# AdaLN attention block followed by a top-one routed expert feed-forward

A Trainium2 kernel in raw Bass, and a series of changes to it. Each change is traced through the code, then its result is given.

The kernel walks 32 batches in `over_batches`: four peeled, a loop of two batches per turn, a peeled tail and a drain, with every engine running its own stream of the same schedule. The vector and GPSIMD engines normalise x, the tensor engine projects q, k and v, and `split` cuts q and k into three bf16 parts that the sync engine stores to DRAM and reloads as stacks for the scores. Gated rows of each token are scattered into `table` at places counted per expert in `next_row`, and `over_tiles` then runs the expert feed-forward over tiles of that table. Counting semaphores order the engines, buffers indexed by `p` are double-buffered by batch parity, and `Steps.then` makes an engine wait for its own preceding instruction.

## The inputs

The reference program's inputs, by name, type and shape:

~~~text
L0_attn_x: float32 [32, 256, 128]
L0_attn_w_in: float32 [384, 128]
L0_attn_b_in: float32 [384]
L0_attn_w_out: float32 [128, 128]
L0_attn_b_out: float32 [128]
L0_ffn_router_w: float32 [128, 14]
L0_ffn_w1: float32 [14, 128, 256]
L0_ffn_b1: float32 [14, 256]
L0_ffn_w2: float32 [14, 256, 128]
L0_ffn_b2: float32 [14, 128]
L0_c: float32 [32, 128]
L0_wmod: float32 [128, 768]
~~~

## The kernel

This version passes the check below. Parts that the changes do not touch are left out, as marked.

~~~python
from contextlib import ExitStack
import concourse.bass as bass
from concourse import mybir
from concourse.alu_op_type import AluOpType as ALU
F32 = mybir.dt.float32
BF16 = mybir.dt.bfloat16
I32 = mybir.dt.int32
ACT = mybir.ActivationFunctionType
AX_X = mybir.AxisListType.X
ds = bass.ds
P = 128
D = 128
B = 32
L = 256
LT = L // P
T = B * LT
NTOK = B * L
H = 16
DH = D // H
E = 14
F = 256
FH = F // P
SCALE = float(DH) ** -0.5
EPS = 1e-5
HU = 4
UNITS = LT * H // HU
RING = 3
BUF_OF = [u % RING for u in range(UNITS)]
BACK = [next(k for k in range(1, 2 * UNITS) if BUF_OF[(u - k) % UNITS] == BUF_OF[u]) for u in range(UNITS)]
Q_PART = [0, 1, 2, 0, 1, 0]
K_PART = [0, 0, 0, 1, 1, 2]
COMBOS = len(Q_PART)
ROOM = NTOK + P
PAD_AT = E * ROOM
H2, X2, GW, ID = 0, D, 2 * D, 3 * D
ROW = 3 * D + 1
NO_TOKEN = float(1 << 20)
SLOTS = 8
NT = -(-(T + E - 1) // SLOTS) * SLOTS
W1X = F + FH
X_CHUNKS = [(0, 1), (1, 2), (2, 4), (4, B)]
MODROWS = 5
def need(eng, sem, value):
    if isinstance(value, int) and value <= 0:
        return
    eng.wait_ge(sem, value)
class Steps:
    def __init__(self, eng, sem, held):
        self.eng, self.sem, self.held, self.base, self.n = eng, sem, held, 0, 0
    def then(self, ins, plain=False):
        self.n += 1
        ins.then_inc(self.sem, 1)
        self.eng.wait_ge(self.sem, self.base + self.n)
        if plain:
            self.plain()
    def plain(self):
        self.eng.sem_inc(self.held, 1)
    def enter(self, i, per_turn):
        self.start = self.base + self.n
        self.base, self.n, self.per_turn = self.start + i * per_turn, 0, per_turn
    def leave(self, turns):
        assert self.n == self.per_turn, self.n
        self.base, self.n = self.start + turns * self.per_turn, 0
PEELED = 4
STEPS_POOL = 10
STEPS_DVE = 14
def over_batches(eng, iteration, drain, steps=None, per_turn=0, before_loop=None):
    for b in range(PEELED):
        iteration(b, b % 2)
    turns = (B - PEELED - 4) // 2
    if before_loop:
        before_loop()
    with eng.Fori(0, turns) as i:
        if steps:
            steps.enter(i, per_turn)
        iteration(2 * i + PEELED, 0)
        iteration(2 * i + PEELED + 1, 1)
    if steps:
        steps.leave(turns)
    for b in range(PEELED + 2 * turns, B):
        iteration(b, b % 2)
    drain(B, 0)
def has_tail(b):
    return not (isinstance(b, int) and b < 1)
def has_routing(b):
    return not (isinstance(b, int) and b < 2)
def has_norm(b):
    return not (isinstance(b, int) and b + 3 >= B)
def has_prep(b):
    return not (isinstance(b, int) and b + 2 >= B)
def over_tiles(eng, step, lag, steps=None, per_turn=0):
    for s in range(SLOTS):
        step(s, s, 0)
    turns = NT // SLOTS - 1
    with eng.Fori(0, turns) as i:
        if steps:
            steps.enter(i, per_turn)
        for s in range(SLOTS):
            step(SLOTS * i + SLOTS + s, s, i + 1)
    if steps:
        steps.leave(turns)
    for s in range(lag):
        step(NT + s, s, turns + 1)
def build_adaln_attention_moe(nc, x, w_qkv, b_qk, b_v, w_out, b_out, router_w, w1x, w2, b2, c_t, wmod,
                              ident, before, expert_row, first_row, tile_numbers, token_numbers, out):
    with ExitStack() as ctx:
        def sb(name, shape, dt=F32):
            return ctx.enter_context(nc.sbuf_tensor(name, shape, dt))
        def ps(name, shape, dt=F32):
            return ctx.enter_context(nc.psum_tensor(name, shape, dt))
        def sem(name):
            return ctx.enter_context(nc.semaphore(name))
        def dram(name, shape, dt=F32):
            return nc.dram_tensor(name, shape, dt, kind="Internal").ap()
        mod_rows = dram("mod_rows", (B, MODROWS * D))
        parts_dram = dram("parts_dram", (2, 2, 3, P, L), BF16)
        table = dram("table", (PAD_AT + P, ROW))
        x_tiles = x.rearrange("b (t p) d -> p (b t) d", p=P)
        out_rows = out.rearrange("b l d -> (b l) d")
        ident_s = sb("ident_s", [P, P])
        before_s = sb("before_s", [P, P], BF16)
        ones_s = sb("ones_s", [P, P], BF16)
        w_qkv_s = sb("w_qkv_s", [P, 3, D])
        b_qk_s = sb("b_qk_s", [P, 2])
        b_v_s = sb("b_v_s", [P, D])
        w_out_s = sb("w_out_s", [P, D])
        b_out_s = sb("b_out_s", [B, D])
        router_s = sb("router_s", [P, E])
        w1x_s = sb("w1x_s", [P, E, W1X])
        w2_s = sb("w2_s", [P, E, FH, D])
        b2_s = sb("b2_s", [P, E, D])
        expert_s = sb("expert_s", [P, 3, E])
        c_s = sb("c_s", [P, B])
        silu_s = sb("silu_s", [P, 3, B])
        wmod_s = sb("wmod_s", [P, 6 * D])
        mod_s = sb("mod_s", [B, 6 * D])
        rows_out = sb("rows_out", [B, MODROWS, D])
        mod_tmp = sb("mod_tmp", [B, 3, 2 * D])
        shift_a = sb("shift_a", [P, B])
        scale_a = sb("scale_a", [P, B])
        minus_half = sb("minus_half", [P, LT])
        eps_s = sb("eps_s", [P, LT])
        batch_s = sb("batch_s", [P, LT], I32)
        centred1 = sb("centred1", [P, LT, D])
        centred2 = sb("centred2", [P, LT, D])
        pad_tile = sb("pad_tile", [P, ROW])
        x_s = sb("x_s", [P, T, D])
        v_s = sb("v_s", [P, T, D])
        q_stack = [sb(f"q_stack{p}", [P, H, L], BF16) for p in range(2)]
        k_stack = [sb(f"k_stack{p}", [P, H, L], BF16) for p in range(2)]
        bn1 = sb("bn1", [P, LT, 6])
        mv1 = sb("mv1", [P, LT, 2])
        rstd1 = sb("rstd1", [P, 2, LT])
        xhat1 = sb("xhat1", [P, LT, D])
        h_t = sb("h_t", [P, L])
        qk = sb("qk", [P, 2, L])
        rest = sb("rest", [P, 2, L])
        parts = sb("parts", [P, 2, 2, 3, L], BF16)
        neg_max = sb("neg_max", [P, 2, UNITS * HU])
        exp_sum = sb("exp_sum", [P, 2, LT * H])
        att = sb("att", [P, 2, LT * H])
        mod_b = [sb(f"mod_b{p}", [P, MODROWS, D]) for p in range(2)]
        w_gated = sb("w_gated", [P, D])
        x_bias = sb("x_bias", [P, LT, D])
# ... lines 165 to 191 left out
        def reuse(offset, *shape):
            size = shape[0] if len(shape) == 1 else shape[0] * shape[1]
            part = x_room[:, offset:offset + size]
            return part if len(shape) == 1 else part.rearrange("p (a b) -> p a b", b=shape[1])
# ... lines 196 to 264 left out
        ranked = sem("ranked")
        placed = sem("placed")
        weighted = sem("weighted")
        scattered = [sem("scattered0"), sem("scattered1")]
        map_ready = sem("map_ready")
# ... lines 270 to 272 left out
        x_turned = sem("x_turned")
        x_t_ready = sem("x_t_ready")
        w1_ready = sem("w1_ready")
        hid_done = sem("hid_done")
        hid_ready = sem("hid_ready")
        y_done = sem("y_done")
        out_ready = sem("out_ready")
        out_stored = [sem(f"out_stored{s}") for s in range(SLOTS)]
        LOADS_IN = 14
        SETS = 8
        block = ctx.enter_context(nc.Block())
        @block.sync
        def _(sp):
            steps = Steps(sp, sp_held, sp_held)
            sp.dma_start(c_s[:, :], c_t).then_inc(w_in_loaded, 16)
            sp.dma_start(wmod_s[:, :], wmod).then_inc(w_in_loaded, 16)
            def load_x(n):
                t = slice(LT * X_CHUNKS[n][0], LT * X_CHUNKS[n][1])
                sp.dma_start(x_s[:, t, :], x_tiles[:, t, :]).then_inc(x_loaded[n], 16)
            load_x(0)
            load_x(1)
            sp.dma_start(ident_s[:, :], ident).then_inc(w_in_loaded, 16)
            sp.dma_start(w_qkv_s[:, :, :], w_qkv).then_inc(w_in_loaded, 16)
            sp.dma_start(b_qk_s[:, :], b_qk).then_inc(w_in_loaded, 16)
            sp.dma_start(b_v_s[:, :], b_v.broadcast_to([P, D])).then_inc(w_in_loaded, 16)
            sp.dma_start(w_out_s[:, :], w_out).then_inc(w_in_loaded, 16)
            sp.dma_start(b_out_s[:, :], b_out.broadcast_to([B, D])).then_inc(w_in_loaded, 16)
            sp.dma_start(router_s[:, :], router_w).then_inc(w_in_loaded, 16)
            sp.dma_start(before_s[:, :], before).then_inc(w_in_loaded, 16)
            sp.dma_start(expert_s[:, :, :], expert_row.broadcast_to([P, 3 * E])).then_inc(w_in_loaded, 16)
            sp.dma_start(tile_no[:, :], tile_numbers).then_inc(w_in_loaded, 16)
            sp.dma_start(token_id[:, :], token_numbers).then_inc(w_in_loaded, 16)
            sp.dma_start(next_row[:, :], first_row.broadcast_to([P, E])).then_inc(w_in_loaded, 16)
            load_x(2)
            load_x(3)
            sp.wait_ge(pad_set, 2)
            sp.dma_start(table[PAD_AT:PAD_AT + P, :], pad_tile[:, :]).then_inc(pad_stored, 16)
            sp.wait_ge(mod_ready, 1)
            sp.dma_start(mod_rows, rows_out[:, :, :].rearrange("b r d -> b (r d)")).then_inc(mod_stored, 16)
            def store_parts(b, p):
                sp.wait_ge(parts_ready, b + 1)
                sp.dma_start(parts_dram[p].rearrange("q s r t -> r (q s) t"),
                             parts[:, p].rearrange("r q s t -> r (q s) t")).then_inc(parts_stored, 16)
                sp.wait_ge(parts_stored, 16 * b + 16)
                steps.plain()
            def load_stacks(b, p):
                for n, (qp, kp) in enumerate(zip(Q_PART, K_PART)):
                    r = slice(DH * n, DH * n + DH)
                    sp.dma_start(q_stack[p][r, :, :], parts_dram[p, 0, qp].rearrange("(h d) t -> d h t", d=DH)).then_inc(stacked[p], 16)
                    sp.dma_start(k_stack[p][r, :, :], parts_dram[p, 1, kp].rearrange("(h d) t -> d h t", d=DH)).then_inc(stacked[p], 16)
            sp.wait_ge(consts_set, SETS)
            for b in range(2):
                store_parts(b, b)
                load_stacks(b, b)
            sp.wait_ge(mod_stored, 16)
            sp.dma_start(w1x_s[:, :, :], w1x).then_inc(w_moe_loaded, 16)
            sp.dma_start(w2_s[:, :, :, :], w2).then_inc(w_moe_loaded, 16)
            sp.dma_start(b2_s[:, :, :], b2.broadcast_to([P, E * D])).then_inc(w_moe_loaded, 16)
            def iteration(b, p):
                if has_prep(b):
                    store_parts(b + 2, p)
                need(sp, weighted, b - 1)
                sp.dma_start(mod_b[p][:, :, :], mod_rows[ds(b, 1), :].broadcast_to([P, MODROWS * D])).then_inc(mod_b_loaded[p], 16)
                if has_prep(b):
                    sp.wait_ge(scored, UNITS * b + UNITS)
                    load_stacks(b + 2, p)
            over_batches(sp, iteration, lambda b, p: None)
            sp.wait_ge(scattered[0], 16 * T // 2)
            sp.wait_ge(scattered[1], 16 * T // 2)
            sp.wait_ge(map_ready, 1)
            for e in range(0, E):
                at = sp.value_load(end_row[0:1, e:e + 1], min_val=e * ROOM, max_val=e * ROOM + NTOK)
                sp.dma_start(table[ds(at, P), :], pad_tile[:, :]).then_inc(tails_padded, 16)
            sp.wait_ge(tails_padded, 16 * E)
            sp.wait_ge(pad_stored, 16)
            def load(j, s, turn):
                at = sp.value_load(tile_row[0:1, ds(j, 1)], min_val=0, max_val=PAD_AT)
                need(sp, out_stored[s], 16 * turn)
                sp.dma_start(rows_in[s][:, :], table[ds(at, P), :]).then_inc(rows_loaded[s], 16)
            over_tiles(sp, load, 0)
            for s in range(SLOTS):
                sp.wait_ge(out_stored[s], 16 * NT // SLOTS)
        @block.gpsimd
        def _(pool):
            steps = Steps(pool, pool_steps, pool_held)
            pool.memset(ones_s[:, :], 1.0).then_inc(consts_set, 1)
            for p in range(2):
                pool.memset(q_stack[p][:, :, :], 0.0).then_inc(consts_set, 1)
                pool.memset(k_stack[p][:, :, :], 0.0).then_inc(consts_set, 1)
            pool.memset(minus_half[:, :], -0.5).then_inc(consts_set, 1)
            pool.memset(eps_s[:, :], EPS).then_inc(consts_set, 1)
            pool.memset(batch_s[:, :], L).then_inc(consts_set, 1)
            pool.memset(pad_tile[:, 0:ID], 0.0).then_inc(pad_set, 1)
            pool.memset(pad_tile[:, ID:ROW].bitcast(I32), int(NO_TOKEN)).then_inc(pad_set, 1)
            pool.wait_ge(consts_set, SETS)
            def normalise(mv, rstd, centred, src, dst):
                def by_token(v):
                    return v.rearrange("p (t o) -> p t o", o=1).broadcast_to([P, LT, D])
                pool.tensor_tensor(centred[:, :, :], src, mv[:, :, 0:1].broadcast_to([P, LT, D]), ALU.subtract)
                steps.then(pool.tensor_tensor(rstd[:, 0, :], mv[:, :, 1], eps_s[:, :], ALU.add))
                steps.then(pool.tensor_tensor(rstd[:, 1, :], rstd[:, 0, :], minus_half[:, :], ALU.pow))
                return pool.tensor_tensor(dst[:, :, :], centred[:, :, :], by_token(rstd[:, 1, :]), ALU.mult)
            def norm_x(b):
                pool.wait_ge(stats1, b + 1)
                need(pool, xhat1_ready, b)
                need(pool, xhat1_turned, b)
                normalise(mv1, rstd1, centred1, x_s[:, ds(LT * b, LT), :], xhat1).then_inc(xhat1_ready, 1)
            def split(b, p):
                pool.wait_ge(qk_ready, b + 1)
                need(pool, parts_stored, 16 * b - 16)
                steps.plain()
                steps.then(pool.tensor_scalar(parts[:, p, :, 0, :], qk[:, :, :], 1.0, None, ALU.mult))
                steps.then(pool.tensor_tensor(rest[:, :, :], qk[:, :, :], parts[:, p, :, 0, :], ALU.subtract), plain=True)
                steps.then(pool.tensor_scalar(parts[:, p, :, 1, :], rest[:, :, :], 1.0, None, ALU.mult))
                pool.tensor_tensor(parts[:, p, :, 2, :], rest[:, :, :], parts[:, p, :, 1, :], ALU.subtract).then_inc(parts_ready, 1)
            def gate(b, p):
                pool.wait_ge(mod_b_loaded[p], 8 * (b - p) + 16)
                need(pool, stats2, b)
                pool.tensor_tensor(w_gated[:, :], w_out_s[:, :], mod_b[p][:, 0, :], ALU.mult)
                pool.tensor_tensor(x_bias[:, :, :], x_s[:, ds(LT * b, LT), :],
                                   mod_b[p][:, 1:2, :].broadcast_to([P, LT, D]), ALU.add).then_inc(gated, 1)
            def attend(b, p):
                pool.wait_ge(att_ready, b + 1)
                need(pool, opt_turned, b)
                for t in range(LT):
                    last = pool.tensor_tensor(
                        opt[:, t, :].rearrange("p (h d) -> p h d", d=DH),
                        v_s[:, ds(LT * b + t, 1), :].rearrange("p t (h d) -> p (t h) d", d=DH),
                        att[:, 1, t * H:t * H + H].rearrange("p (h o) -> p h o", o=1).broadcast_to([P, H, DH]),
                        ALU.mult)
                last.then_inc(opt_ready, 1)
            def norm_x2(b, p):
# ... lines 405 to 409 left out
                pool.tensor_tensor(rows[p][:, :, H2:H2 + D], h_scaled[:, :, :],
                                   mod_b[p][:, 3:4, :].broadcast_to([P, LT, D]), ALU.add).then_inc(h2_ready, 1)
            def scatter(b, p):
                pool.wait_ge(placed, b + 1)
                pool.tensor_tensor(rows[p][:, :, ID:ROW].bitcast(I32), token_id[:, :].rearrange("p (t o) -> p t o", o=1),
                                   batch_s[:, :].rearrange("p (t o) -> p t o", o=1), ALU.add)
                steps.then(pool.tensor_tensor(token_id[:, :], token_id[:, :], batch_s[:, :], ALU.add), plain=True)
                for t in range(LT):
                    last = pool.tensor_scalar(rows[p][:, t, GW:GW + D], mod_b[p][:, 4, :], weight[:, 1, t:t + 1], None, ALU.mult)
                last.then_inc(weighted, 1)
                pool.wait_ge(weighted, b + 1)
                steps.plain()
                for t in range(LT):
                    pool.indirect_dma_start(table, bass.IndirectOffsetOnAxis(ap=place_i[p][:, t:t + 1], axis=0),
                                            rows[p][:, t, :], None).then_inc(scattered[p], 16)
            pool.wait_ge(w_in_loaded, 16 * LOADS_IN)
            for b in range(2):
                norm_x(b)
                split(b, b)
            norm_x(2)
            def iteration(b, p):
                if has_tail(b):
                    gate(b - 1, 1 - p)
                    attend(b - 1, 1 - p)
                if has_norm(b):
                    norm_x(b + 3)
                if has_routing(b):
                    scatter(b - 2, p)
                if has_tail(b):
                    norm_x2(b - 1, 1 - p)
                if has_prep(b):
                    split(b + 2, p)
            def drain(b, p):
                gate(b - 1, 1 - p)
                attend(b - 1, 1 - p)
                scatter(b - 2, p)
                norm_x2(b - 1, 1 - p)
                scatter(b - 1, 1 - p)
            over_batches(pool, iteration, drain, steps, 2 * STEPS_POOL)
            def store(j, s, turn):
                pool.wait_ge(out_ready, j + 1)
                steps.plain()
                pool.indirect_dma_start(out_rows, bass.IndirectOffsetOnAxis(ap=rows_in[s][:, ID:ROW].bitcast(I32), axis=0),
                                        out_s[s][:, :], None, bounds_check=NTOK - 1, oob_is_err=False).then_inc(out_stored[s], 16)
            over_tiles(pool, store, 0)
        @block.scalar
        def _(act):
            act.wait_ge(w_in_loaded, 16 * LOADS_IN)
            act.activation(silu_s[:, 0, :], c_s[:, :], ACT.Exp, scale=-1.0).then_inc(exp_c, 1)
            def iteration(b, p):
                for u in range(UNITS):
                    act.wait_ge(maxed, UNITS * b + u + 1)
                    buf = scores[:, BUF_OF[u], :]
                    for k in range(HU):
                        n = u * HU + k
                        last = act.activation(buf[:, k * L:k * L + L], buf[:, k * L:k * L + L], ACT.Exp,
                                              bias=neg_max[:, p, n:n + 1], accum_out=exp_sum[:, p, n:n + 1])
                    last.then_inc(exped, 1)
                    if u == 3 and has_routing(b):
                        router_exp(b - 2)
            def router_exp(b):
                act.wait_ge(below_ready, b + 1)
                act.activation(exp_l[:, :, :], below[:, :, :], ACT.Exp).then_inc(expl_ready, 1)
            def drain(b, p):
                router_exp(b - 2)
                router_exp(b - 1)
            over_batches(act, iteration, drain)
            def gelu(j, s, turn):
                if isinstance(j, int) and j < 1:
                    return
                m = (s - 1) % 2
                act.wait_ge(hid_done, j)
                need(act, y_done, j - 2)
                for f in range(FH):
                    last = act.activation(hid[:, m, f, :], hidden[m][:, f * P:f * P + P], ACT.Gelu,
                                          bias=w1_e[:, m, F + f:F + f + 1])
                last.then_inc(hid_ready, 1)
            over_tiles(act, gelu, 1)
        @block.tensor
        def _(pe):
            pe.wait_ge(silu_done, 1)
            pe.wait_ge(w_in_loaded, 16 * LOADS_IN)
            silu = silu_s[:, 2, :]
            for n in range(2):
# ... lines 494 to 497 left out
            def turn_x(b):
                pe.wait_ge(xhat1_ready, b + 1)
                need(pe, v_ready, b)
                need(pe, stats2, b - 3)
                for t in range(LT):
                    last = pe.transpose(xhat_v[:, t * P:t * P + P], xhat1[:, t, :], ident_s[:, :])
                last.then_inc(xhat1_turned, 1)
            def project_v(b):
                pe.wait_ge(h_ready, b + 1)
                for t in range(LT):
                    last = pe.matmul(xhat_v[:, t * P:t * P + P], h_t[:, t * P:t * P + P], w_qkv_s[:, 2, :], start=True, stop=True)
                last.then_inc(v_done, 1)
            def project_qk(b):
                need(pe, placed, b - 3)
                need(pe, qk_ready, b)
                for n in range(2):
                    last = pe.matmul(side_b[:, n * L:n * L + L], w_qkv_s[:, n, :], h_t[:, :], start=True, stop=True)
                last.then_inc(qk_done, 1)
# ... lines 516 to 525 left out
            def turn_opt(b, ahead):
                pe.wait_ge(opt_ready, b + 1)
                need(pe, stats2, b)
                pe.wait_ge(v_ready, ahead)
                for t in range(LT):
                    last = pe.transpose(opt_pr[:, t * P:t * P + P], opt[:, t, :], ident_s[:, :])
                last.then_inc(opt_turned, 1)
            def project_out(b):
                pe.wait_ge(opt_t_ready, b + 1)
                pe.wait_ge(gated, b + 1)
                for t in range(LT):
                    last = pe.matmul(opt_pr[:, t * P:t * P + P], opt_t[:, t * P:t * P + P], w_gated[:, :], start=True, stop=True)
                last.then_inc(projected, 1)
            def turn_h2(b, p, ahead):
                pe.wait_ge(h2_ready, b + 1)
                need(pe, placed, b)
                pe.wait_ge(qk_ready, ahead)
                for t in range(LT):
                    last = pe.transpose(h2_turn[:, t * P:t * P + P], rows[p][:, t, H2:H2 + D], ident_s[:, :])
                last.then_inc(h2_turned, 1)
            def route(b):
                pe.wait_ge(h2_t_ready, b + 1)
                for t in range(LT):
                    last = pe.matmul(logit_p[:, t * E:t * E + E], h2_t[:, t * P:t * P + P], router_s[:, :], start=True, stop=True)
                last.then_inc(logits_done, 1)
            def rank(b):
                pe.wait_ge(hot_ready, b + 1)
                pe.matmul(rank_p[:, 0:E], before_s[:, :], one_hot_b[:, 0, :], start=True, stop=True)
                pe.matmul(rank_p[:, E:2 * E], before_s[:, :], one_hot_b[:, 1, :], start=True, stop=False)
                pe.matmul(rank_p[:, E:2 * E], ones_s[:, :], one_hot_b[:, 0, :], start=False, stop=True)
                pe.matmul(total_p, ones_s[:, :], one_hot_b[:, 0, :], start=True, stop=False)
                pe.matmul(total_p, ones_s[:, :], one_hot_b[:, 1, :], start=False, stop=True).then_inc(ranked, 1)
            pe.wait_ge(w_in_loaded, 16 * LOADS_IN)
            pe.wait_ge(mod_ready, 1)
            for b in range(2):
# ... lines 561 to 563 left out
            def up_to(b):
                return min(b, B) if isinstance(b, int) else b
            def iteration(b, p):
                score(b, p, 0)
                if has_prep(b):
                    turn_x(b + 2)
                if has_routing(b):
                    turn_h2(b - 2, p, up_to(b + 2))
                score(b, p, 1)
                if has_routing(b):
                    route(b - 2)
                score(b, p, 2)
                if has_prep(b):
                    project_v(b + 2)
                score(b, p, 3)
                if has_routing(b):
                    rank(b - 2)
                if has_tail(b):
                    turn_opt(b - 1, up_to(b + 3))
                score(b, p, 4)
                if has_prep(b):
                    project_qk(b + 2)
                if has_tail(b):
                    project_out(b - 1)
                score(b, p, 5)
                score(b, p, 6)
                score(b, p, 7)
            def drain(b, p):
                turn_h2(b - 2, p, B)
                route(b - 2)
                rank(b - 2)
                turn_opt(b - 1, B)
                project_out(b - 1)
                turn_h2(b - 1, 1 - p, B)
                route(b - 1)
                rank(b - 1)
# ... lines 600 to 602 left out
            def tile(j, s, turn):
# ... lines 604 to 608 left out
                if not (static and not 0 <= j - 1 < NT):
# ... lines 610 to 613 left out
                    for f in range(FH):
                        last = pe.matmul(hidden[m][:, f * P:f * P + P], w1_e[:, m, f * P:f * P + P], x_t[:, m, :], start=True, stop=True)
                    last.then_inc(hid_done, 1)
                if not (static and not 0 <= j - 2 < NT):
                    m = s % 2
                    e = pe.value_load(tile_expert[0:1, ds(j - 2, 1)], min_val=0, max_val=E - 1)
                    pe.wait_ge(hid_ready, j - 1)
                    need(pe, out_ready, j - 3)
                    for f in range(FH):
                        last = pe.matmul(expert_out[m], hid[:, m, f, :], w2_s[:, ds(e, 1), f, :], start=(f == 0), stop=(f == FH - 1))
                    last.then_inc(y_done, 1)
            over_tiles(pe, tile, 2)
        @block.vector
        def _(dve):
            steps = Steps(dve, dve_steps, dve_held)
            dve.wait_ge(exp_c, 1)
            steps.then(dve.tensor_scalar(silu_s[:, 0, :], silu_s[:, 0, :], 1.0, None, ALU.add))
            steps.then(dve.reciprocal(silu_s[:, 1, :], silu_s[:, 0, :]))
            dve.tensor_tensor(silu_s[:, 2, :], c_s[:, :], silu_s[:, 1, :], ALU.mult).then_inc(silu_done, 1)
            dve.wait_ge(w_in_loaded, 16 * LOADS_IN)
            dve.tensor_scalar(w_qkv_s[:, 0, :], w_qkv_s[:, 0, :], SCALE, None, ALU.mult)
            dve.tensor_scalar(b_qk_s[:, 0:1], b_qk_s[:, 0:1], SCALE, None, ALU.mult)
            dve.wait_ge(mod_done, 1)
            for n in range(2):
                dve.tensor_copy(mod_s[:, n * 3 * D:(n + 1) * 3 * D], scores[0:B, 0, n * 512:n * 512 + 3 * D])
            dve.tensor_copy(shift_a[:, :], scores[:, 1, 0:B])
            steps.then(dve.tensor_scalar(scale_a[:, :], scores[:, 1, 512:512 + B], 1.0, None, ALU.add))
            for n, chunk in enumerate((2, 5)):
                g = mod_s[:, chunk * D:chunk * D + D]
                w = slice(n * D, n * D + D)
                steps.then(dve.tensor_scalar(mod_tmp[:, 0, w], g, 0.0, 2.0, ALU.is_ge, ALU.mult))
                steps.then(dve.tensor_scalar(mod_tmp[:, 1, w], g, -1.0, None, ALU.mult))
                steps.then(dve.tensor_tensor(mod_tmp[:, 2, w], mod_tmp[:, 1, w], g, ALU.max))
                steps.then(dve.tensor_scalar(mod_tmp[:, 1, w], mod_tmp[:, 2, w], 0.25, None, ALU.max))
                steps.then(dve.tensor_scalar(mod_tmp[:, 2, w], mod_tmp[:, 0, w], -1.0, None, ALU.add))
                steps.then(dve.tensor_tensor(rows_out[:, (0, 4)[n], :], mod_tmp[:, 1, w], mod_tmp[:, 2, w], ALU.mult))
            dve.tensor_tensor(rows_out[:, 1, :], rows_out[:, 0, :], b_out_s[:, :], ALU.mult)
            dve.tensor_scalar(rows_out[:, 2, :], mod_s[:, 4 * D:5 * D], 1.0, None, ALU.add)
            dve.tensor_copy(rows_out[:, 3, :], mod_s[:, 3 * D:4 * D]).then_inc(mod_ready, 1)
            def stats(src, bn, mv):
# ... lines 654 to 659 left out
            def stats_x(b, p):
                if isinstance(b, int):
                    dve.wait_ge(x_loaded[next(n for n, c in enumerate(X_CHUNKS) if c[0] <= b < c[1])], 16)
                need(dve, xhat1_ready, b)
                stats(lambda t: x_s[:, ds(LT * b + t, 1), :].rearrange("p t d -> p (t d)"), bn1, mv1).then_inc(stats1, 1)
            def make_h(b):
                dve.wait_ge(xhat1_turned, b + 1)
                dve.tensor_scalar(h_t[:, :], xhat_v, scale_a[:, ds(b, 1)], shift_a[:, ds(b, 1)], ALU.mult, ALU.add).then_inc(h_ready, 1)
            def take_qk(b):
                dve.wait_ge(qk_done, b + 1)
                need(dve, parts_ready, b)
                dve.tensor_tensor(qk[:, :, :], side_b[:, :].rearrange("p (s t) -> p s t", s=2),
                                  b_qk_s[:, :].rearrange("p (s o) -> p s o", o=1).broadcast_to([P, 2, L]), ALU.add).then_inc(qk_ready, 1)
            def take_v(b):
                dve.wait_ge(v_done, b + 1)
                dve.tensor_tensor(v_s[:, ds(LT * b, LT), :], xhat_v.rearrange("p (t d) -> p t d", t=LT),
                                  b_v_s[:, :].rearrange("p (o d) -> p o d", o=1).broadcast_to([P, LT, D]), ALU.add).then_inc(v_ready, 1)
            def row_max(b, p, u):
                dve.wait_ge(scored, UNITS * b + u + 1)
                dve.tensor_reduce(neg_max[:, p, u * HU:u * HU + HU], scores[:, BUF_OF[u], :].rearrange("p (h m) -> p h m", h=HU),
                                  AX_X, ALU.max, negate=True).then_inc(maxed, 1)
            def attention_sums(b, p):
                dve.wait_ge(exped, UNITS * b + UNITS)
                need(dve, opt_ready, b)
                steps.then(dve.reciprocal(att[:, 0, :], exp_sum[:, p, :]))
                dve.tensor_tensor(att[:, 1, :], exp_sum[:, p, :], att[:, 0, :], ALU.mult).then_inc(att_ready, 1)
            def take_opt(b):
                dve.wait_ge(opt_turned, b + 1)
                dve.tensor_copy(opt_t[:, :], opt_pr).then_inc(opt_t_ready, 1)
            def residual(b, p):
                dve.wait_ge(projected, b + 1)
                need(dve, scattered[p], 8 * LT * (b - p))
                steps.then(dve.tensor_tensor(rows[p][:, :, X2:X2 + D], opt_pr.rearrange("p (t d) -> p t d", t=LT), x_bias[:, :, :], ALU.add))
                need(dve, h2_ready, b)
                stats(lambda t: rows[p][:, t, X2:X2 + D], bn2, mv2).then_inc(stats2, 1)
            def take_h2(b):
                dve.wait_ge(h2_turned, b + 1)
                dve.tensor_copy(h2_t[:, :], h2_turn).then_inc(h2_t_ready, 1)
            def bcast(v):
                return v.rearrange("p (t o) -> p t o", o=1).broadcast_to([P, LT, E])
            def per_tile(v):
                return v.rearrange("p (o e) -> p o e", o=1).broadcast_to([P, LT, E])
            def choose(b):
                dve.wait_ge(logits_done, b + 1)
                steps.then(dve.tensor_copy(logit[:, :, :], logit_p.rearrange("p (t e) -> p t e", t=LT)))
                steps.then(dve.tensor_reduce(top[:, :], logit[:, :, :], AX_X, ALU.max))
                dve.tensor_tensor(below[:, :, :], logit[:, :, :], bcast(top[:, :]), ALU.subtract).then_inc(below_ready, 1)
                steps.then(dve.tensor_tensor(is_top[:, :, :], logit[:, :, :], bcast(top[:, :]), ALU.is_equal))
                steps.then(dve.tensor_tensor(place[:, 0], is_top[:, :, :], per_tile(expert_s[:, 0, :]), ALU.mult))
# ... lines 709 to 711 left out
            def find_place(b, p):
                dve.wait_ge(expl_ready, b + 1)
                steps.then(dve.tensor_reduce(weight[:, 0, :], exp_l[:, :, :], AX_X, ALU.add))
                need(dve, weighted, b)
                dve.reciprocal(weight[:, 1, :], weight[:, 0, :])
                dve.wait_ge(ranked, b + 1)
                steps.then(dve.tensor_tensor(place[:, 0], rank_p.rearrange("p (t e) -> p t e", t=LT), per_tile(next_row[:, :]), ALU.add))
                steps.then(dve.tensor_tensor(place[:, 1], place[:, 0], one_hot[:, :, :], ALU.mult))
                steps.then(dve.tensor_reduce(place_f[:, :], place[:, 1], AX_X, ALU.add))
                dve.tensor_tensor(next_row[:, :], next_row[:, :], total_p, ALU.add)
                dve.tensor_copy(place_i[p][:, :], place_f[:, :]).then_inc(placed, 1)
            for b in range(2):
                stats_x(b, b)
# ... lines 725 to 727 left out
            stats_x(2, 0)
            def iteration(b, p):
                row_max(b, p, 0)
                if has_prep(b):
                    make_h(b + 2)
                row_max(b, p, 1)
                if has_tail(b):
                    attention_sums(b - 1, 1 - p)
                if has_routing(b):
                    take_h2(b - 2)
                row_max(b, p, 2)
                if has_routing(b):
                    choose(b - 2)
                row_max(b, p, 3)
                if has_prep(b):
                    take_v(b + 2)
                if has_norm(b):
                    stats_x(b + 3, 1 - p)
                row_max(b, p, 4)
                if has_routing(b):
                    find_place(b - 2, p)
                if has_tail(b):
                    take_opt(b - 1)
                row_max(b, p, 5)
                if has_prep(b):
                    take_qk(b + 2)
                if has_tail(b):
                    residual(b - 1, 1 - p)
                row_max(b, p, 6)
                row_max(b, p, 7)
            def drain(b, p):
                attention_sums(b - 1, 1 - p)
                take_h2(b - 2)
                choose(b - 2)
                find_place(b - 2, p)
                take_opt(b - 1)
                residual(b - 1, 1 - p)
                take_h2(b - 1)
                choose(b - 1)
                find_place(b - 1, 1 - p)
            over_batches(dve, iteration, drain, steps, 2 * STEPS_DVE, lambda: dve.wait_ge(x_loaded[3], 16))
            first_e = expert_s[:, 2, :]
            dve.wait_ge(placed, B)
            steps.then(dve.tensor_tensor(count_f[:, 0, :], next_row[:, :], first_e, ALU.subtract))
            steps.then(dve.tensor_scalar(count_f[:, 1, :], count_f[:, 0, :], float(P - 1), None, ALU.add))
            steps.then(dve.tensor_copy(count_i[:, 0, :], count_f[:, 1, :]))
            steps.then(dve.tensor_scalar(count_i[:, 1, :], count_i[:, 0, :], P.bit_length() - 1, None, ALU.arith_shift_right))
            steps.then(dve.tensor_copy(count_f[:, 2, :], count_i[:, 1, :]))
            at, shift = 2, 1
            while shift < E:
                to = {2: 3, 3: 4, 4: 3}[at]
                dve.tensor_copy(count_f[:, to, 0:shift], count_f[:, at, 0:shift])
                steps.then(dve.tensor_tensor(count_f[:, to, shift:E], count_f[:, at, shift:E], count_f[:, at, 0:E - shift], ALU.add))
                at, shift = to, 2 * shift
            upto = count_f[0:1, at, :]
            steps.then(dve.tensor_tensor(count_f[:, 5, :], count_f[:, at, :], count_f[:, 2, :], ALU.subtract))
            from_ = count_f[0:1, 5, :]
            steps.then(dve.tensor_scalar(count_f[:, 6, :], count_f[:, 5, :], -float(P), None, ALU.mult))
            steps.then(dve.tensor_tensor(count_f[:, 7, :], count_f[:, 6, :], first_e, ALU.add))
            dve.tensor_copy(end_row[:, :], next_row[0:1, :])
            tiles = tile_no[:, :].rearrange("p (j o) -> p j o", o=1).broadcast_to([1, NT, E])
            def experts(v):
                return v.rearrange("p (o e) -> p o e", o=1).broadcast_to([1, NT, E])
# ... lines 791 to 806 left out
            def tile(j, s, turn):
                static = isinstance(j, int)
                if not (static and j >= NT):
                    m = s % 2
                    e = dve.value_load(tile_expert[0:1, ds(j, 1)], min_val=0, max_val=E - 1)
                    need(dve, hid_ready, j - 1)
                    dve.tensor_copy(w1_e[:, m, :], w1x_s[:, ds(e, 1), :].rearrange("p o f -> p (o f)")).then_inc(w1_ready, 1)
                    dve.wait_ge(x_turned, j + 1)
                    dve.tensor_copy(x_t[:, m, :], turned[m]).then_inc(x_t_ready, 1)
                if not (static and not 0 <= j - 2 < NT):
                    m, r = s % 2, (s - 2) % SLOTS
                    e = dve.value_load(tile_expert[0:1, ds(j - 2, 1)], min_val=0, max_val=E - 1)
                    dve.wait_ge(y_done, j - 1)
                    steps.then(dve.tensor_tensor(y_s[:, 0, :], expert_out[m], b2_s[:, ds(e, 1), :].rearrange("p o d -> p (o d)"), ALU.add))
                    steps.then(dve.tensor_tensor(y_s[:, 1, :], y_s[:, 0, :], rows_in[r][:, GW:GW + D], ALU.mult))
                    dve.tensor_tensor(out_s[r][:, :], y_s[:, 1, :], rows_in[r][:, X2:X2 + D], ALU.add).then_inc(out_ready, 1)
            over_tiles(dve, tile, 2, steps, 2 * SLOTS)
def _laid_out(inp):
    import ml_dtypes
    import numpy as np
    w_in = inp["L0_attn_w_in"].reshape(H, 3, DH, D)
    b_in = inp["L0_attn_b_in"].reshape(H, 3, DH)
    w1 = inp["L0_ffn_w1"].transpose(1, 0, 2)
    b1 = inp["L0_ffn_b1"].reshape(E, FH, P).transpose(2, 0, 1)
    experts = np.arange(E)
    arrays = {
        "x": inp["L0_attn_x"],
        "w_qkv": w_in.transpose(3, 1, 0, 2).reshape(D, 3, D),
        "b_qk": b_in[:, 0:2].transpose(0, 2, 1).reshape(D, 2),
        "b_v": b_in[:, 2].reshape(1, D),
        "w_out": inp["L0_attn_w_out"].T,
        "b_out": inp["L0_attn_b_out"].reshape(1, D),
        "router_w": inp["L0_ffn_router_w"],
        "w1x": np.concatenate([w1, b1], axis=2),
        "w2": inp["L0_ffn_w2"].reshape(E, FH, P, D).transpose(2, 0, 1, 3),
        "b2": inp["L0_ffn_b2"].reshape(1, E * D),
        "c_t": inp["L0_c"].T,
        "wmod": inp["L0_wmod"],
        "ident": np.eye(P, dtype=np.float32),
        "before": np.triu(np.ones((P, P)), 1).astype(ml_dtypes.bfloat16),
        "expert_row": np.concatenate([E - experts, experts, experts * ROOM]).astype(np.float32).reshape(1, 3 * E),
        "first_row": (experts * ROOM).astype(np.float32).reshape(1, E),
        "tile_numbers": np.arange(NT, dtype=np.float32).reshape(1, NT),
        "token_numbers": np.arange(-L, 0, dtype=np.int32).reshape(LT, P).T,
    }
    return {k: np.ascontiguousarray(v) for k, v in arrays.items()}
def kernel(**inputs):
    import concourse.bacc as _bacc
    import numpy as _np
    from concourse.bass_utils import run_bass_kernel_spmd as _run
    arrays = _laid_out({k: _np.asarray(v) for k, v in inputs.items()})
    nc = _bacc.Bacc("TRN2", target_bir_lowering=False, num_devices=1)
    feeds, args = {}, []
    for name, a in arrays.items():
        feeds[f"in_{name}_dram"] = a
        args.append(nc.dram_tensor(f"in_{name}_dram", a.shape, mybir.dt.from_np(a.dtype), kind="ExternalInput").ap())
    args.append(nc.dram_tensor("out_0_dram", (B, L, D), F32, kind="ExternalOutput").ap())
# ... lines 864 to 867 left out
~~~

## The check

Each version is built for the chip and then run in the instruction-level simulator with its race detector on. The run must end, and the outputs must be finite and agree with the reference within bounds. A version can fail by a data race (a PSUM bank conflict among them), a semaphore race, a deadlock, NaN or inf, wrong values, a read of memory that it has not written, or a refusal by the build. The simulator fills memory that was never written with NaN and refuses most reads of bytes that still belong to an earlier tile.

## Change 1, to the kernel above

~~~diff
--- before.py
+++ after.py
@@ -61,23 +61,22 @@
     def leave(self, turns):
         assert self.n == self.per_turn, self.n
         self.base, self.n = self.start + turns * self.per_turn, 0
-PEELED = 4
 STEPS_POOL = 10
 STEPS_DVE = 14
 def over_batches(eng, iteration, drain, steps=None, per_turn=0, before_loop=None):
-    for b in range(PEELED):
-        iteration(b, b % 2)
-    turns = (B - PEELED - 4) // 2
+    iteration(0, 0)
+    iteration(1, 1)
+    turns = (B - 6) // 2
     if before_loop:
         before_loop()
     with eng.Fori(0, turns) as i:
         if steps:
             steps.enter(i, per_turn)
-        iteration(2 * i + PEELED, 0)
-        iteration(2 * i + PEELED + 1, 1)
+        iteration(2 * i + 2, 0)
+        iteration(2 * i + 3, 1)
     if steps:
         steps.leave(turns)
-    for b in range(PEELED + 2 * turns, B):
+    for b in range(2 + 2 * turns, B):
         iteration(b, b % 2)
     drain(B, 0)
 def has_tail(b):
@@ -767,7 +766,6 @@
                 find_place(b - 1, 1 - p)
             over_batches(dve, iteration, drain, steps, 2 * STEPS_DVE, lambda: dve.wait_ge(x_loaded[3], 16))
             first_e = expert_s[:, 2, :]
-            dve.wait_ge(placed, B)
             steps.then(dve.tensor_tensor(count_f[:, 0, :], next_row[:, :], first_e, ALU.subtract))
             steps.then(dve.tensor_scalar(count_f[:, 1, :], count_f[:, 0, :], float(P - 1), None, ALU.add))
             steps.then(dve.tensor_copy(count_i[:, 0, :], count_f[:, 1, :]))
~~~

The change peels two batches instead of four ahead of the loop in `over_batches`, and deletes the vector engine's wait on `placed` before the expert counts are formed. Two things are to be checked: whether every wait in the loop has a valid and sufficient value at batch 2, and whether the last update of `next_row` has landed before the subtraction into `count_f` reads it.

`turns = (B - 6) // 2` is 13, so the loop takes batches 2 to 27, with 2 batches ahead and 4 behind. At batch 2 `turn_h2(0)` asks `placed` for 0, `find_place(0)` asks `weighted` for 0 and `residual(1)` asks `scattered[1]` for 0, all satisfied at once. `split(4)` asks `parts_stored` for 48, which is the stores of batches 0, 1 and 2. These values are valid and sufficient.

`drain(B, 0)` ends in `find_place(31, 1)`. Its last awaited step is the reduction into `place_f`. Behind it come the add into `next_row`, which raises nothing, and the copy into `place_i[p]`, which raises `placed`. The subtraction into `count_f` follows and reads `next_row` with no wait between.

The Trainium skill, page "VectorE: DVE Perf Modes", says the drain does not make a same-engine read after write safe. It also reports that one intervening vector instruction removed the stale reads it measured, and the `place_i` copy is one, so a chip as measured there is not harmed. The race detector still finds an unordered read.

Verdict: it fails with a data race.

Result: the version failed with a data race.

~~~text
RaceCondition: Single-core race (core 0)
READ(next_row) without proper synchronization with prior op WRITE(next_row) which is DVE instruction #1271, but this READ is only synchronized with DVE instructions through #1270.
Prior Instruction I-4052 : DVE TensorTensor wait:S[dve_steps]>=463 out=[dt.float32@next_row_set:[[14, 128], [1, 14]]] in=[dt.float32@next_row_set:[[14, 128], [1, 14]], dt.float32@side_b_set+320:[[512, 128], [1, 14]]] op=AluOpType.add 
Current Instruction I-4054 : DVE TensorTensor out=[dt.float32@count_f_set:[[112, 128], [1, 14]]] in=[dt.float32@next_row_set:[[14, 128], [1, 14]], dt.float32@expert_s_set+28:[[42, 128], [1, 14]]] op=AluOpType.subtract  update:S[dve_steps]++1
~~~

## Change 2, to the kernel above

~~~diff
--- before.py
+++ after.py
@@ -119,6 +119,7 @@
         out_rows = out.rearrange("b l d -> (b l) d")
         ident_s = sb("ident_s", [P, P])
         before_s = sb("before_s", [P, P], BF16)
+        before_f = sb("before_f", [P, P])
         ones_s = sb("ones_s", [P, P], BF16)
         w_qkv_s = sb("w_qkv_s", [P, 3, D])
         b_qk_s = sb("b_qk_s", [P, 2])
@@ -140,6 +141,7 @@
         scale_a = sb("scale_a", [P, B])
         minus_half = sb("minus_half", [P, LT])
         eps_s = sb("eps_s", [P, LT])
+        zero_s = sb("zero_s", [P, 2])
         batch_s = sb("batch_s", [P, LT], I32)
         centred1 = sb("centred1", [P, LT, D])
         centred2 = sb("centred2", [P, LT, D])
@@ -279,7 +281,7 @@
         out_ready = sem("out_ready")
         out_stored = [sem(f"out_stored{s}") for s in range(SLOTS)]
         LOADS_IN = 14
-        SETS = 8
+        SETS = 9
         block = ctx.enter_context(nc.Block())
         @block.sync
         def _(sp):
@@ -298,7 +300,7 @@
             sp.dma_start(w_out_s[:, :], w_out).then_inc(w_in_loaded, 16)
             sp.dma_start(b_out_s[:, :], b_out.broadcast_to([B, D])).then_inc(w_in_loaded, 16)
             sp.dma_start(router_s[:, :], router_w).then_inc(w_in_loaded, 16)
-            sp.dma_start(before_s[:, :], before).then_inc(w_in_loaded, 16)
+            sp.dma_start(before_f[:, :], before).then_inc(w_in_loaded, 16)
             sp.dma_start(expert_s[:, :, :], expert_row.broadcast_to([P, 3 * E])).then_inc(w_in_loaded, 16)
             sp.dma_start(tile_no[:, :], tile_numbers).then_inc(w_in_loaded, 16)
             sp.dma_start(token_id[:, :], token_numbers).then_inc(w_in_loaded, 16)
@@ -329,10 +331,10 @@
             sp.dma_start(w2_s[:, :, :, :], w2).then_inc(w_moe_loaded, 16)
             sp.dma_start(b2_s[:, :, :], b2.broadcast_to([P, E * D])).then_inc(w_moe_loaded, 16)
             def iteration(b, p):
+                need(sp, weighted, b - 1)
+                sp.dma_start(mod_b[p][:, :, :], mod_rows[ds(b, 1), :].broadcast_to([P, MODROWS * D])).then_inc(mod_b_loaded[p], 16)
                 if has_prep(b):
                     store_parts(b + 2, p)
-                need(sp, weighted, b - 1)
-                sp.dma_start(mod_b[p][:, :, :], mod_rows[ds(b, 1), :].broadcast_to([P, MODROWS * D])).then_inc(mod_b_loaded[p], 16)
                 if has_prep(b):
                     sp.wait_ge(scored, UNITS * b + UNITS)
                     load_stacks(b + 2, p)
@@ -380,10 +382,10 @@
             def split(b, p):
                 pool.wait_ge(qk_ready, b + 1)
                 need(pool, parts_stored, 16 * b - 16)
-                steps.plain()
-                steps.then(pool.tensor_scalar(parts[:, p, :, 0, :], qk[:, :, :], 1.0, None, ALU.mult))
-                steps.then(pool.tensor_tensor(rest[:, :, :], qk[:, :, :], parts[:, p, :, 0, :], ALU.subtract), plain=True)
-                steps.then(pool.tensor_scalar(parts[:, p, :, 1, :], rest[:, :, :], 1.0, None, ALU.mult))
+                zeros = zero_s[:, :].rearrange("p (s o) -> p s o", o=1).broadcast_to([P, 2, L])
+                steps.then(pool.tensor_tensor(parts[:, p, :, 0, :], qk[:, :, :], zeros, ALU.add))
+                steps.then(pool.tensor_tensor(rest[:, :, :], qk[:, :, :], parts[:, p, :, 0, :], ALU.subtract))
+                steps.then(pool.tensor_tensor(parts[:, p, :, 1, :], rest[:, :, :], zeros, ALU.add))
                 pool.tensor_tensor(parts[:, p, :, 2, :], rest[:, :, :], parts[:, p, :, 1, :], ALU.subtract).then_inc(parts_ready, 1)
             def gate(b, p):
                 pool.wait_ge(mod_b_loaded[p], 8 * (b - p) + 16)
@@ -631,6 +633,7 @@
             steps.then(dve.reciprocal(silu_s[:, 1, :], silu_s[:, 0, :]))
             dve.tensor_tensor(silu_s[:, 2, :], c_s[:, :], silu_s[:, 1, :], ALU.mult).then_inc(silu_done, 1)
             dve.wait_ge(w_in_loaded, 16 * LOADS_IN)
+            dve.tensor_copy(before_s[:, :], before_f[:, :])
             dve.tensor_scalar(w_qkv_s[:, 0, :], w_qkv_s[:, 0, :], SCALE, None, ALU.mult)
             dve.tensor_scalar(b_qk_s[:, 0:1], b_qk_s[:, 0:1], SCALE, None, ALU.mult)
             dve.wait_ge(mod_done, 1)
@@ -822,7 +825,6 @@
                     dve.tensor_tensor(out_s[r][:, :], y_s[:, 1, :], rows_in[r][:, X2:X2 + D], ALU.add).then_inc(out_ready, 1)
             over_tiles(dve, tile, 2, steps, 2 * SLOTS)
 def _laid_out(inp):
-    import ml_dtypes
     import numpy as np
     w_in = inp["L0_attn_w_in"].reshape(H, 3, DH, D)
     b_in = inp["L0_attn_b_in"].reshape(H, 3, DH)
@@ -843,7 +845,7 @@
         "c_t": inp["L0_c"].T,
         "wmod": inp["L0_wmod"],
         "ident": np.eye(P, dtype=np.float32),
-        "before": np.triu(np.ones((P, P)), 1).astype(ml_dtypes.bfloat16),
+        "before": np.triu(np.ones((P, P)), 1).astype(np.float32),
         "expert_row": np.concatenate([E - experts, experts, experts * ROOM]).astype(np.float32).reshape(1, 3 * E),
         "first_row": (experts * ROOM).astype(np.float32).reshape(1, E),
         "tile_numbers": np.arange(NT, dtype=np.float32).reshape(1, NT),
~~~

The change loads `before` as float32 and converts it on the vector engine, raises `SETS` to 9, makes `split` add `zero_s`, and moves the `mod_b` load ahead of `store_parts`. Two things are to be checked: whether the increments of `consts_set` reach the `SETS` that its waiters ask for, and whether `zero_s` holds zeros before `split` reads it.

The GPSIMD memsets raise `consts_set` once for `ones_s`, four times for the stacks, and once each for `minus_half`, `eps_s` and `batch_s`: 8 in all. The diff sets `SETS = 9` and adds no increment. Both `pool.wait_ge(consts_set, SETS)` and `sp.wait_ge(consts_set, SETS)` stand at 8 of 9.

The GPSIMD engine stops ahead of `norm_x(0)`, so `xhat1_ready` stays 0 and `turn_x(0)` on the tensor engine waits for 1. `xhat1_turned` stays 0, which holds `make_h(0)`, and with it q, k and the scores. `row_max` gets no `scored`, so the scalar engine's first batch waits for `maxed` at 1. The sync engine stops ahead of `store_parts(0, 0)`, so no stack is loaded. The engine whose memsets feed `consts_set` is itself behind the wait, and every stream is parked.

`zero_s` is a second fault: the diff that introduces it only declares and reads it. `split(0, 0)` lies behind the GPSIMD engine's stopped wait, so that read is never reached and the deadlock is met first.

Verdict: it deadlocks.

Result: the version deadlocked.

~~~text
DeadlockException: Deadlock detected!
simulate(): machine quiescent with 41 timeline(s) still parked — deadlock:
  core 0 I-1597: parked on DeviceAcquire { device: Engine { engine: Activation, component: WAIT_STAGE }, role: OTHER, parts: DeviceParts { mask: 65535, mode: 0 } }
  core 0 I-1597: parked on SemWait { wait: SyncWait { sync_type: semaphore, id: 134, ant_name: Some("maxed"), wait_mode: sem_ge_imm, wait_value: Some(1), wait_reg: None }, receive_overhead_ns: 8 }
  core 0 I-1598: parked on DeviceAcquire { device: Engine { engine: Activation, component: WAIT_STAGE }, role: OTHER, parts: DeviceParts { mask: 65535, mode: 0 } }
  core 0 I-1599: parked on DeviceAcquire { device: Engine { engine: Activation, component: WAIT_STAGE }, role: OTHER, parts: DeviceParts { mask: 65535, mode: 0 } }
[cut]
~~~

## Change 3, to the kernel above

~~~diff
--- before.py
+++ after.py
@@ -767,7 +767,6 @@
                 find_place(b - 1, 1 - p)
             over_batches(dve, iteration, drain, steps, 2 * STEPS_DVE, lambda: dve.wait_ge(x_loaded[3], 16))
             first_e = expert_s[:, 2, :]
-            dve.wait_ge(placed, B)
             steps.then(dve.tensor_tensor(count_f[:, 0, :], next_row[:, :], first_e, ALU.subtract))
             steps.then(dve.tensor_scalar(count_f[:, 1, :], count_f[:, 0, :], float(P - 1), None, ALU.add))
             steps.then(dve.tensor_copy(count_i[:, 0, :], count_f[:, 1, :]))
~~~

The change deletes the vector engine's own wait for `placed` to reach `B` between the last batch and the expert counts. Two things are to be checked: whether the last `find_place` update of `next_row` is complete before the subtraction into `count_f` reads it, and whether the later copy of `next_row` into `end_row` is still ordered behind that update.

`drain(B, 0)` makes `find_place(31, 1)` the last batch work on the vector engine. There `steps.then` awaits the reduction into `place_f`. After it stand `dve.tensor_tensor(next_row[:, :], next_row[:, :], total_p, ALU.add)`, with no increment, and the copy into `place_i[p]`, which raises `placed` to 32. With the wait deleted, the next vector instruction subtracts `first_e` from `next_row` into `count_f`, and the newest wait passed still belongs to the `place_f` reduction.

The copy into `end_row` comes after twelve awaited steps: five up to `count_f[:, 2, :]`, four in the shift loop and three behind it. Those steps are younger than the add on a strict first-in first-out queue, so that copy is ordered.

The subtraction has no such cover, so it races with the add. The Trainium skill, page "VectorE: DVE Perf Modes", asks for a semaphore on a same-engine read after write. It also found one intervening instruction enough in its measurements, and the `place_i` copy is one, so a chip as measured there is not harmed, while the detector still finds the read unordered.

Verdict: it fails with a data race.

Result: the version failed with a data race.

~~~text
RaceCondition: Single-core race (core 0)
READ(next_row) without proper synchronization with prior op WRITE(next_row) which is DVE instruction #1271, but this READ is only synchronized with DVE instructions through #1270.
Prior Instruction I-4598 : DVE TensorTensor wait:S[dve_steps]>=463 out=[dt.float32@next_row_set:[[14, 128], [1, 14]]] in=[dt.float32@next_row_set:[[14, 128], [1, 14]], dt.float32@side_b_set+320:[[512, 128], [1, 14]]] op=AluOpType.add 
Current Instruction I-4600 : DVE TensorTensor out=[dt.float32@count_f_set:[[112, 128], [1, 14]]] in=[dt.float32@next_row_set:[[14, 128], [1, 14]], dt.float32@expert_s_set+28:[[42, 128], [1, 14]]] op=AluOpType.subtract  update:S[dve_steps]++1
~~~

## Change 4, to the kernel above

~~~diff
--- before.py
+++ after.py
@@ -119,6 +119,7 @@
         out_rows = out.rearrange("b l d -> (b l) d")
         ident_s = sb("ident_s", [P, P])
         before_s = sb("before_s", [P, P], BF16)
+        before_f = sb("before_f", [P, P])
         ones_s = sb("ones_s", [P, P], BF16)
         w_qkv_s = sb("w_qkv_s", [P, 3, D])
         b_qk_s = sb("b_qk_s", [P, 2])
@@ -298,7 +299,7 @@
             sp.dma_start(w_out_s[:, :], w_out).then_inc(w_in_loaded, 16)
             sp.dma_start(b_out_s[:, :], b_out.broadcast_to([B, D])).then_inc(w_in_loaded, 16)
             sp.dma_start(router_s[:, :], router_w).then_inc(w_in_loaded, 16)
-            sp.dma_start(before_s[:, :], before).then_inc(w_in_loaded, 16)
+            sp.dma_start(before_f[:, :], before).then_inc(w_in_loaded, 16)
             sp.dma_start(expert_s[:, :, :], expert_row.broadcast_to([P, 3 * E])).then_inc(w_in_loaded, 16)
             sp.dma_start(tile_no[:, :], tile_numbers).then_inc(w_in_loaded, 16)
             sp.dma_start(token_id[:, :], token_numbers).then_inc(w_in_loaded, 16)
@@ -631,6 +632,7 @@
             steps.then(dve.reciprocal(silu_s[:, 1, :], silu_s[:, 0, :]))
             dve.tensor_tensor(silu_s[:, 2, :], c_s[:, :], silu_s[:, 1, :], ALU.mult).then_inc(silu_done, 1)
             dve.wait_ge(w_in_loaded, 16 * LOADS_IN)
+            dve.tensor_copy(before_s[:, :], before_f[:, :])
             dve.tensor_scalar(w_qkv_s[:, 0, :], w_qkv_s[:, 0, :], SCALE, None, ALU.mult)
             dve.tensor_scalar(b_qk_s[:, 0:1], b_qk_s[:, 0:1], SCALE, None, ALU.mult)
             dve.wait_ge(mod_done, 1)
@@ -843,7 +845,7 @@
         "c_t": inp["L0_c"].T,
         "wmod": inp["L0_wmod"],
         "ident": np.eye(P, dtype=np.float32),
-        "before": np.triu(np.ones((P, P)), 1).astype(ml_dtypes.bfloat16),
+        "before": np.triu(np.ones((P, P)), 1).astype(np.float32),
         "expert_row": np.concatenate([E - experts, experts, experts * ROOM]).astype(np.float32).reshape(1, 3 * E),
         "first_row": (experts * ROOM).astype(np.float32).reshape(1, E),
         "tile_numbers": np.arange(NT, dtype=np.float32).reshape(1, NT),
~~~

The change supplies `before` as float32, loads it into a new buffer `before_f`, and converts it into the bf16 `before_s` with a vector copy. Two things are to be checked: whether the load into `before_f` is complete and matches its dtype when the copy reads it, and whether the copy into `before_s` is ordered before the matmuls of `rank`.

`_laid_out` now makes `before` a float32 array, and `kernel` takes the DRAM dtype from `a.dtype`. `before_f` is declared without a dtype, so it is `F32`, and the sync engine's load moves float32 to float32 with no cast. The load still raises `w_in_loaded` by 16 as one of the 14 loads, from `c_s` to `next_row`, so `16 * LOADS_IN` = 224 is reached only when all have landed. `dve.tensor_copy(before_s[:, :], before_f[:, :])` stands directly behind that wait. The triangle holds only 0 and 1, both exact in bf16.

The copy raises nothing itself. Behind it on the vector engine come the awaited step into `scale_a`, twelve awaited steps for the two gates, and the copy that raises `mod_ready`. The vector queue is strict first-in first-out, so each of those waits passes after the `before_s` copy is done. The tensor engine runs `pe.wait_ge(mod_ready, 1)` ahead of its batch work, and `rank(0)` belongs to batch iteration 2, behind that wait. `before_s` is full when the matmul reads it.

Verdict: it passes the check.

Result: the version passed the check.

## Change 5, on top of change 4

~~~diff
--- before.py
+++ after.py
@@ -141,6 +141,7 @@
         scale_a = sb("scale_a", [P, B])
         minus_half = sb("minus_half", [P, LT])
         eps_s = sb("eps_s", [P, LT])
+        zero_s = sb("zero_s", [P, 2])
         batch_s = sb("batch_s", [P, LT], I32)
         centred1 = sb("centred1", [P, LT, D])
         centred2 = sb("centred2", [P, LT, D])
@@ -280,7 +281,7 @@
         out_ready = sem("out_ready")
         out_stored = [sem(f"out_stored{s}") for s in range(SLOTS)]
         LOADS_IN = 14
-        SETS = 8
+        SETS = 9
         block = ctx.enter_context(nc.Block())
         @block.sync
         def _(sp):
@@ -330,10 +331,10 @@
             sp.dma_start(w2_s[:, :, :, :], w2).then_inc(w_moe_loaded, 16)
             sp.dma_start(b2_s[:, :, :], b2.broadcast_to([P, E * D])).then_inc(w_moe_loaded, 16)
             def iteration(b, p):
+                need(sp, weighted, b - 1)
+                sp.dma_start(mod_b[p][:, :, :], mod_rows[ds(b, 1), :].broadcast_to([P, MODROWS * D])).then_inc(mod_b_loaded[p], 16)
                 if has_prep(b):
                     store_parts(b + 2, p)
-                need(sp, weighted, b - 1)
-                sp.dma_start(mod_b[p][:, :, :], mod_rows[ds(b, 1), :].broadcast_to([P, MODROWS * D])).then_inc(mod_b_loaded[p], 16)
                 if has_prep(b):
                     sp.wait_ge(scored, UNITS * b + UNITS)
                     load_stacks(b + 2, p)
@@ -362,6 +363,7 @@
                 pool.memset(k_stack[p][:, :, :], 0.0).then_inc(consts_set, 1)
             pool.memset(minus_half[:, :], -0.5).then_inc(consts_set, 1)
             pool.memset(eps_s[:, :], EPS).then_inc(consts_set, 1)
+            pool.memset(zero_s[:, :], 0.0).then_inc(consts_set, 1)
             pool.memset(batch_s[:, :], L).then_inc(consts_set, 1)
             pool.memset(pad_tile[:, 0:ID], 0.0).then_inc(pad_set, 1)
             pool.memset(pad_tile[:, ID:ROW].bitcast(I32), int(NO_TOKEN)).then_inc(pad_set, 1)
@@ -381,10 +383,10 @@
             def split(b, p):
                 pool.wait_ge(qk_ready, b + 1)
                 need(pool, parts_stored, 16 * b - 16)
-                steps.plain()
-                steps.then(pool.tensor_scalar(parts[:, p, :, 0, :], qk[:, :, :], 1.0, None, ALU.mult))
-                steps.then(pool.tensor_tensor(rest[:, :, :], qk[:, :, :], parts[:, p, :, 0, :], ALU.subtract), plain=True)
-                steps.then(pool.tensor_scalar(parts[:, p, :, 1, :], rest[:, :, :], 1.0, None, ALU.mult))
+                zeros = zero_s[:, :].rearrange("p (s o) -> p s o", o=1).broadcast_to([P, 2, L])
+                steps.then(pool.tensor_tensor(parts[:, p, :, 0, :], qk[:, :, :], zeros, ALU.add))
+                steps.then(pool.tensor_tensor(rest[:, :, :], qk[:, :, :], parts[:, p, :, 0, :], ALU.subtract))
+                steps.then(pool.tensor_tensor(parts[:, p, :, 1, :], rest[:, :, :], zeros, ALU.add))
                 pool.tensor_tensor(parts[:, p, :, 2, :], rest[:, :, :], parts[:, p, :, 1, :], ALU.subtract).then_inc(parts_ready, 1)
             def gate(b, p):
                 pool.wait_ge(mod_b_loaded[p], 8 * (b - p) + 16)
@@ -824,7 +826,6 @@
                     dve.tensor_tensor(out_s[r][:, :], y_s[:, 1, :], rows_in[r][:, X2:X2 + D], ALU.add).then_inc(out_ready, 1)
             over_tiles(dve, tile, 2, steps, 2 * SLOTS)
 def _laid_out(inp):
-    import ml_dtypes
     import numpy as np
     w_in = inp["L0_attn_w_in"].reshape(H, 3, DH, D)
     b_in = inp["L0_attn_b_in"].reshape(H, 3, DH)
~~~

The change adds a zeroed `zero_s` counted in `SETS`, makes `split` add it instead of multiplying by 1.0, drops two `plain` increments and an import, and moves the `mod_b` load ahead of `store_parts`. Two things are to be checked: whether the earlier wait on `weighted` closes no cycle through `scatter` and `split`, and whether the remaining waits order every access to `parts` and `rest`.

At sync iteration b the moved wait asks for `weighted` at b-1, which `scatter(b - 2, p)` raises. The next line, `store_parts(b + 2, p)`, asks for `parts_ready` at b+3, raised by `split(b + 2, p)`. In GPSIMD iteration b the scatter, with its own wait for `weighted` at b-1, precedes that split. `store_parts` thus gains no new condition and no cycle closes. The same count shows that batch b-2 has finished with `mod_b[p]`.

`split(b, p)` waits for `parts_stored` at 16b-16, the full increments of stores 0 to b-2, so `parts[:, p]` is free. Three `steps.then` calls await each product before its reader. `rest` is last read by the instruction that raises `parts_ready`; `take_qk(b + 1)` waits for that count at b+1 before raising `qk_ready`, for which the next split waits. The removed `plain` calls only did `sem_inc` and left the step count at three.

The memset of `zero_s` brings the counted memsets to nine, matching `SETS = 9`. `before` is float32 in the version it starts from, so the dropped import has no user.

Verdict: it passes the check.

Result: the version passed the check.

## Change 6, on top of change 5

~~~diff
--- before.py
+++ after.py
@@ -119,7 +119,6 @@
         out_rows = out.rearrange("b l d -> (b l) d")
         ident_s = sb("ident_s", [P, P])
         before_s = sb("before_s", [P, P], BF16)
-        before_f = sb("before_f", [P, P])
         ones_s = sb("ones_s", [P, P], BF16)
         w_qkv_s = sb("w_qkv_s", [P, 3, D])
         b_qk_s = sb("b_qk_s", [P, 2])
@@ -300,7 +299,7 @@
             sp.dma_start(w_out_s[:, :], w_out).then_inc(w_in_loaded, 16)
             sp.dma_start(b_out_s[:, :], b_out.broadcast_to([B, D])).then_inc(w_in_loaded, 16)
             sp.dma_start(router_s[:, :], router_w).then_inc(w_in_loaded, 16)
-            sp.dma_start(before_f[:, :], before).then_inc(w_in_loaded, 16)
+            sp.dma_start(before_s[:, :], before).then_inc(w_in_loaded, 16)
             sp.dma_start(expert_s[:, :, :], expert_row.broadcast_to([P, 3 * E])).then_inc(w_in_loaded, 16)
             sp.dma_start(tile_no[:, :], tile_numbers).then_inc(w_in_loaded, 16)
             sp.dma_start(token_id[:, :], token_numbers).then_inc(w_in_loaded, 16)
@@ -634,7 +633,6 @@
             steps.then(dve.reciprocal(silu_s[:, 1, :], silu_s[:, 0, :]))
             dve.tensor_tensor(silu_s[:, 2, :], c_s[:, :], silu_s[:, 1, :], ALU.mult).then_inc(silu_done, 1)
             dve.wait_ge(w_in_loaded, 16 * LOADS_IN)
-            dve.tensor_copy(before_s[:, :], before_f[:, :])
             dve.tensor_scalar(w_qkv_s[:, 0, :], w_qkv_s[:, 0, :], SCALE, None, ALU.mult)
             dve.tensor_scalar(b_qk_s[:, 0:1], b_qk_s[:, 0:1], SCALE, None, ALU.mult)
             dve.wait_ge(mod_done, 1)
@@ -826,6 +824,7 @@
                     dve.tensor_tensor(out_s[r][:, :], y_s[:, 1, :], rows_in[r][:, X2:X2 + D], ALU.add).then_inc(out_ready, 1)
             over_tiles(dve, tile, 2, steps, 2 * SLOTS)
 def _laid_out(inp):
+    import ml_dtypes
     import numpy as np
     w_in = inp["L0_attn_w_in"].reshape(H, 3, DH, D)
     b_in = inp["L0_attn_b_in"].reshape(H, 3, DH)
@@ -846,7 +845,7 @@
         "c_t": inp["L0_c"].T,
         "wmod": inp["L0_wmod"],
         "ident": np.eye(P, dtype=np.float32),
-        "before": np.triu(np.ones((P, P)), 1).astype(np.float32),
+        "before": np.triu(np.ones((P, P)), 1).astype(ml_dtypes.bfloat16),
         "expert_row": np.concatenate([E - experts, experts, experts * ROOM]).astype(np.float32).reshape(1, 3 * E),
         "first_row": (experts * ROOM).astype(np.float32).reshape(1, E),
         "tile_numbers": np.arange(NT, dtype=np.float32).reshape(1, NT),
~~~

The change removes `before_f` and its vector copy, restores the `ml_dtypes` import, and again loads `before` as bf16 straight into `before_s`. Two things are to be checked: whether the host array, the DRAM tensor and `before_s` agree in dtype so that the load needs no cast, and whether the wait on `w_in_loaded` orders that load before `rank` reads `before_s`.

`"before"` is built with `.astype(ml_dtypes.bfloat16)`, and the import stands again at the top of `_laid_out`. `np.ascontiguousarray` keeps the dtype, `kernel` declares the DRAM tensor with `mybir.dt.from_np(a.dtype)`, and `before_s` is declared `[P, P], BF16`. Source and destination are both 128 by 128 bf16, so the sync engine's transfer is a plain copy; a casting transfer would have to be issued from the GPSIMD engine. The two uses of `before_f`, its load and its copy, leave together with its declaration.

The load raises `w_in_loaded` by 16 and remains one of 14 loads, so 14 × 16 = 224 equals `16 * LOADS_IN`, and that total is complete only when every load has landed. The tensor engine itself runs `pe.wait_ge(w_in_loaded, 16 * LOADS_IN)` near its start and again ahead of its batches. `rank(0)`, in batch iteration 2, is issued behind both. The removed vector copy carried no increment, so no count changes, and `rank` reads a filled `before_s`.

Verdict: it passes the check.

Result: the version passed the check.

## Change 7, to the kernel above

~~~diff
--- before.py
+++ after.py
@@ -61,23 +61,22 @@
     def leave(self, turns):
         assert self.n == self.per_turn, self.n
         self.base, self.n = self.start + turns * self.per_turn, 0
-PEELED = 4
 STEPS_POOL = 10
 STEPS_DVE = 14
 def over_batches(eng, iteration, drain, steps=None, per_turn=0, before_loop=None):
-    for b in range(PEELED):
-        iteration(b, b % 2)
-    turns = (B - PEELED - 4) // 2
+    iteration(0, 0)
+    iteration(1, 1)
+    turns = (B - 6) // 2
     if before_loop:
         before_loop()
     with eng.Fori(0, turns) as i:
         if steps:
             steps.enter(i, per_turn)
-        iteration(2 * i + PEELED, 0)
-        iteration(2 * i + PEELED + 1, 1)
+        iteration(2 * i + 2, 0)
+        iteration(2 * i + 3, 1)
     if steps:
         steps.leave(turns)
-    for b in range(PEELED + 2 * turns, B):
+    for b in range(2 + 2 * turns, B):
         iteration(b, b % 2)
     drain(B, 0)
 def has_tail(b):
~~~

The change removes `PEELED`, runs two batches instead of four ahead of the loop in `over_batches`, and starts the loop at batch 2 with one more turn. Two things are to be checked: whether every wait computed from the loop variable has a valid and sufficient value at batch 2, and whether `stats_x` reads only rows of `x_s` whose `x_loaded` semaphore has been awaited.

`turns = (B - 6) // 2` is 13, so the loop takes batches 2 to 27, with 0 and 1 ahead and 28 to 31 behind. For a loop variable all four `has_` tests are true, and they are true for the integers 2 to 27 as well, so each turn does its batches' work. `need` drops only integers, so low values are now issued as waits. At batch 2 `turn_h2(0)` asks `placed` for 0, `find_place(0)` asks `weighted` for 0, and `residual(1)` asks `scattered[1]` for 0, since batch 1 is the first user of `rows[1]`; these pass at once. At batch 3 `residual(2)` asks `scattered[0]` for 32, the two scatters of batch 0. `split(4)` asks `parts_stored` for 48, three stores.

`stats_x` waits by itself when its batch is an integer, which covers batches 0 to 4, the last through `x_loaded[3]`. Inside the loop it reads batches 5 to 30, all in the chunk `(4, B)`. `before_loop` has made the vector engine wait for `x_loaded[3]` at 16. Batch 31 is an integer again.

Verdict: it passes the check.

Result: the version passed the check.

## Change 8, on top of change 7

~~~diff
--- before.py
+++ after.py
@@ -282,7 +282,6 @@
         block = ctx.enter_context(nc.Block())
         @block.sync
         def _(sp):
-            steps = Steps(sp, sp_held, sp_held)
             sp.dma_start(c_s[:, :], c_t).then_inc(w_in_loaded, 16)
             sp.dma_start(wmod_s[:, :], wmod).then_inc(w_in_loaded, 16)
             def load_x(n):
@@ -313,7 +312,6 @@
                 sp.dma_start(parts_dram[p].rearrange("q s r t -> r (q s) t"),
                              parts[:, p].rearrange("r q s t -> r (q s) t")).then_inc(parts_stored, 16)
                 sp.wait_ge(parts_stored, 16 * b + 16)
-                steps.plain()
             def load_stacks(b, p):
                 for n, (qp, kp) in enumerate(zip(Q_PART, K_PART)):
                     r = slice(DH * n, DH * n + DH)
~~~

The change removes the sync engine's `Steps` object and the `sp_held` increment that followed the wait on `parts_stored` in `store_parts`. Two things are to be checked: whether `load_stacks` still reads `parts_dram` only after the matching store has raised `parts_stored` in full, and whether nothing else in the kernel depends on `sp_held` or on the sync engine's `steps`.

`store_parts` issues its store with `.then_inc(parts_stored, 16)` and then runs `sp.wait_ge(parts_stored, 16 * b + 16)`. Each call waits before the next store is issued, so one store is in flight at a time and the count 16(b+1) is reached only when the store of batch b has landed in full. The twelve loads of `load_stacks` are issued by the same engine behind that wait, and a semaphore wait holds the issuing sequencer before the transfer is dispatched. The removed increment stood after the wait, which remains.

`steps` is a local name of the sync block, which is printed whole, and its one use there was `steps.plain()`. `over_batches(sp, iteration, lambda b, p: None)` and `over_tiles(sp, load, 0)` pass no steps, so `enter`, `leave` and `then` were never called on it. `plain` performs only `sem_inc`; the class waits in `then`, on `self.sem`. The loads announce themselves on `stacked[p]`, and `split` frees `parts` by `parts_stored`, so no order between these buffers rested on `sp_held`.

Verdict: it passes the check.

Result: the version passed the check.
